# A change to a kernel

A Trainium2 kernel in raw Bass. Each change is traced through the code before it is run; then its result is given, and at the end why.

## The inputs

From the reference program:

~~~python
kernel_name = 'mk_adj_ffn_d1_adj_r2_70d53b'
~~~

The reference program's inputs, by name, type and shape:

~~~text
x: float32 [16, 512, 128]
adj: float32 [16, 512, 512]
L0_gnn_w_se: float32 [3, 128]
L0_gnn_b_se: float32 [3]
L0_gnn_conv1_w: float32 [128, 128, 1]
L0_gnn_bn1_g: float32 [128]
L0_gnn_bn1_b: float32 [128]
L0_gnn_bn1_m: float32 [128]
L0_gnn_bn1_v: float32 [128]
L0_gnn_conv2_w: float32 [128, 128, 17]
L0_gnn_bn2_g: float32 [128]
L0_gnn_bn2_b: float32 [128]
L0_gnn_bn2_m: float32 [128]
L0_gnn_bn2_v: float32 [128]
L0_gnn_w_msg: float32 [128, 128]
L0_gnn_b_msg: float32 [128]
L0_gnn_w_ih: float32 [384, 256]
L0_gnn_b_ih: float32 [384]
L0_gnn_w_hh: float32 [384, 128]
L0_gnn_b_hh: float32 [384]
L0_ffn_gamma: float32 [128]
L0_ffn_beta: float32 [128]
L0_ffn_Wr: float32 [128, 8]
L0_ffn_br: float32 [8]
L0_ffn_W1: float32 [8, 128, 256]
L0_ffn_b1: float32 [8, 256]
L0_ffn_W2: float32 [8, 256, 128]
L0_ffn_b2: float32 [8, 128]
~~~

## The kernel

This version passes the check below. Parts that the changes do not touch are left out, as marked.

~~~python
from contextlib import ExitStack
import numpy as np
import concourse.bass as bass
from concourse import mybir
F32 = mybir.dt.float32
F32R = mybir.dt.float32r
U32 = mybir.dt.uint32
ALU = mybir.AluOpType
ACT = mybir.ActivationFunctionType
P = 128
GRAPHS = 16
NODES = 512
NT = NODES // P
TAPS = 17
PAD = TAPS // 2
EXPERTS = 8
HALVES = 2
EPS = 1e-5
LAG = 2
PARTS = 3
SLOTS = 4
RINGS = 3
SE, CONV1, MSG = 0, 1, 2
CONV_A = 3
TAPS_A = (TAPS + 1) // 2
CONV_B = CONV_A + TAPS_A
TAPS_B = TAPS // 2
IH = CONV_B + TAPS_B
HH = IH + 6
W1 = HH + 3
W2 = W1 + 16
BLOCKS = W2 + 16
CONV_S = BLOCKS
WCOLS = BLOCKS * P
HALF = NODES // 2
PADDED = NODES + 2 * PAD
K_U, K_V, K_B2 = 0, 1, 2
K_BLOCKS = K_B2 + 1
(V_G1, V_G2, V_V1, V_V2, V_B1, V_B2, V_M1, V_M2, V_IH, V_HH, V_GAMMA, V_BETA, V_SE, V_EB1, V_BR, V_BM,
 V_WR) = (0, 1, 2, 3, 4, 5, 6, 7, 8, 11, 14, 15, 16, 17, 33, 33 + EXPERTS, 34 + EXPERTS)
VCOLS = V_WR + EXPERTS
D_SC1, D_SC2, D_BI1, D_BI2, D_R, D_Z = range(6)
C_ID = 0
C_GU = C_ID + P
C_GV = C_GU + 1
C_IOTA = C_GV + 1
C_HALF = C_IOTA + EXPERTS
CCOLS = C_HALF + NT
def constants():
    c = np.zeros((P, CCOLS), np.float32)
    c[:, C_ID:C_ID + P] = np.eye(P)
    for r in range(4):
        c[32 * r:32 * r + 32, C_GU] = 0.0 if r < 2 else -1.0
        c[32 * r:32 * r + 32, C_GV] = 0.0 if r % 2 == 0 else -1.0
    c[:, C_IOTA:C_IOTA + EXPERTS] = np.arange(EXPERTS)
    c[:, C_HALF:C_HALF + NT] = -0.5
    return c
def selections():
    k = np.zeros((P, K_BLOCKS, P), np.float32)
    for r in range(4):
        for i in range(3):
            for src in (0, 32):
                k[src + i, K_U, 32 * r + i] = -2.0
                k[src + i, K_V, 32 * r + i] = 1.0
            for src in (64, 96):
                k[src + i, K_U, 32 * r + 3] = 1.0
                k[src + i, K_V, 32 * r + 4] = 1.0
        k[3, K_U, 32 * r + 4] = 1.0
        k[3, K_V, 32 * r + 3] = 1.0
    return k
def gnn_moe(nc, x, adj_t, weights, stacks, vectors, consts, w_rows, out):
    x_v = x.rearrange("g (t p) d -> g p t d", p=P)
    adj_v = adj_t.rearrange("g (t p) n -> g p t n", p=P)
    out_v = out.rearrange("g (t p) d -> g p t d", p=P)
    with ExitStack() as ctx:
        def sb(name, shape, dt=F32):
            return ctx.enter_context(nc.sbuf_tensor(name, shape, dt))
        def under(name, shape, dt=F32):
            with nc.sbuf_tensor(name, shape, dt) as tensor:
                return tensor
        def bank(name):
            return ctx.enter_context(nc.psum_tensor(name, [P, 512], F32))
        def sem(name):
            return ctx.enter_context(nc.semaphore(name))
# ... lines 85 to 87 left out
        vec = sb("vec", [P, VCOLS])
        dv = sb("dv", [P, 8])
        cst = sb("cst", [P, CCOLS])
        sel = sb("sel", [P, K_BLOCKS * P], F32R)
        b2_s = sel[:, K_B2 * P:(K_B2 + 1) * P]
        ge = w_raw[:, 0:SLOTS * NODES].rearrange("p (s n) -> p s n", s=SLOTS)
        hw = w_raw[:, SLOTS * NODES:].rearrange("p (s n) -> p s n", s=SLOTS)
        x_ln = sb("x_ln", [P, NT, P])
# ... lines 96 to 109 left out
        cv_h = sb("cv_h", [P, 3, PADDED // 2], F32R)
        cv_l = sb("cv_l", [P, 3, PADDED // 2], F32R)
        both = sb("both", [P, HALF])
        s_s = sb("s_s", [P, NODES], F32R)
        msg_h = sb("msg_h", [P, NT, P], F32R)
        msg_l = sb("msg_l", [P, NT, P], F32R)
        a_l = under("a_l", [P, NT, NODES], F32R)
        ex = sb("ex", [P, NT, NODES])
        s_f, msg_f, y_s = (ex[:, j, :] for j in range(1, NT))
        a_h = sb("a_h", [P, NT, NODES], F32R)
        xc_h = sb("xc_h", [P, NODES], F32R)
        xc_l = sb("xc_l", [P, NODES], F32R)
        nm_h = sb("nm_h", [P, NODES], F32R)
        nm_l = sb("nm_l", [P, NODES], F32R)
        u_s, v_s = nm_h, nm_l
        tr = sb("tr", [P, NODES])
        tz = sb("tz", [P, NODES])
        gr = sb("gr", [P, NODES])
# ... lines 128 to 143 left out
        hot = sb("hot", [P, NT, 2, EXPERTS])
        w_tok = sb("w_tok", [P, NT, P])
        wT_s = sb("wT_s", [P, NODES], F32R)
        stage = under("stage", [P, (9 + K_BLOCKS + 16) * P])
        hw_h = sb("hw_h", [P, RINGS * HALVES, NODES], F32R)
        hw_l = sb("hw_l", [P, RINGS * HALVES, NODES], F32R)
        o_s = sb("o_s", [P, NT, P])
        xn = o_s
        parts = {
            "first": (SE, 3, w_raw[:, (TAPS + TAPS_B) * P:(TAPS + TAPS_B + 3) * P]),
            "conv_s": (CONV_S, TAPS_B, w_raw[:, TAPS * P:(TAPS + TAPS_B) * P]),
            "conv_a": (CONV_A, TAPS_A, w_raw[:, 0:TAPS_A * P]),
            "conv_b": (CONV_B, TAPS_B, w_raw[:, TAPS_A * P:TAPS * P]),
            "gates": (IH, 9, stage[:, 0:9 * P]),
            "w1": (W1, 16, stage[:, (9 + K_BLOCKS) * P:]),
            "w2": (W2, 16, w_raw[:, 0:16 * P]),
        }
        stacks_raw = stage[:, 9 * P:(9 + K_BLOCKS) * P]
        G0, G1, G2, H0, H1, Y, C2, M = (bank(n) for n in ("G0", "G1", "G2", "H0", "H1", "Y", "C2", "M"))
        HB = (H0, H1)
        DIST = (G1, G2, G1, G2)
        w_loaded, w_hi_done, w_lo_done = (
            {name: sem(f"{what}_{name}") for name in parts} for what in ("w_loaded", "w_hi", "w_lo"))
        vec_loaded, cst_loaded = sem("vec_loaded"), sem("cst_loaded")
        conv_summed = sem("conv_summed")
        zeroed = sem("zeroed")
        stacked = sem("stacked")
        sel_loaded, sel_done = sem("sel_loaded"), sem("sel_done")
        dv_step, dv_pow = sem("dv_step"), sem("dv_pow")
        x_ln_loaded, x_res_loaded, adj_loaded, out_stored = map(
            sem, ("x_ln_loaded", "x_res_loaded", "adj_loaded", "out_stored"))
        w_stored = sem("w_stored")
        wb_loaded = [sem(f"wb_loaded{i}") for i in range(2)]
        pe_xnT, pe_xT, pe_conv1, pe_s, pe_msg, pe_router, pe_uv, pe_dist, pe_wT, pe_conv2, pe_msgT = map(
            sem, ("pe_xnT", "pe_xT", "pe_conv1", "pe_s", "pe_msg", "pe_router", "pe_uv", "pe_dist", "pe_wT",
                  "pe_conv2", "pe_msgT"))
        pe_conv_s = sem("pe_conv_s")
        pe_h, pe_y, pe_nmp, pe_r, pe_z, pe_n, pe_outT, pe_yT = map(
            sem, ("pe_h", "pe_y", "pe_nmp", "pe_r", "pe_z", "pe_n", "pe_outT", "pe_yT"))
        xnT_f32, xlT_f32, h1_f32, s_f32, msg_f32, msg_hi, gap_tanh, uv_hi, exp_done, wT_hi = map(
            sem, ("xnT_f32", "xlT_f32", "h1_f32", "s_f32", "msg_f32", "msg_hi", "gap_tanh", "uv_hi",
                  "exp_done", "wT_hi"))
        both_f32, wT_f32 = sem("both_f32"), sem("wT_f32")
        gelu_done, hw_hi, xc_hi, nmp_hi, r_tanh, z_tanh, n_tanh, y_copied = map(
            sem, ("gelu_done", "hw_hi", "xc_hi", "nmp_hi", "r_tanh", "z_tanh", "n_tanh", "y_copied"))
        ln1_step, xl_ready, ln2_step, xn_ready, x1_ready, x1_kept = map(
            sem, ("ln1_step", "xl_ready", "ln2_step", "xn_ready", "x1_ready", "x1_kept"))
        xnT_hi, xnT_split, xlT_hi, xlT_split, odd_hi, odd_split, s_hi, s_split, msg_split = map(
            sem, ("xnT_hi", "xnT_split", "xlT_hi", "xlT_split", "odd_hi", "odd_split", "s_hi", "s_split", "msg_split"))
        xlT_kept, rt_step, uv_split, wT_split, a_prod, a_hi, xc_pre, xc_split, hw_f32 = map(
            sem, ("xlT_kept", "rt_step", "uv_split", "wT_split", "a_prod", "a_hi", "xc_pre", "xc_split", "hw_f32"))
        diff_f32, diff_hi, diff_split = map(sem, ("diff_f32", "diff_hi", "diff_split"))
# ... lines 196 to 200 left out
        def hi(block, width=P):
            return w_hi[:, block * P:block * P + width]
        def lo(block, width=P):
            return w_lo[:, block * P:block * P + width]
        def is_graph(g, n):
            return isinstance(g, int) and g == n
        def wait_split(engine, f, n):
            if not is_graph(f, GRAPHS - 1):
                engine.wait_ge(hw_lo, 16 * f + n + 1)
            elif n % 2:
                engine.wait_ge(hw_lo_dve, n // 2 + 1)
            else:
                engine.wait_ge(hw_lo, 16 * f + n // 2 + 1)
        def hidden_bank(e, h, gnn):
            return (G1, C2)[h] if not gnn and e >= 2 and e % 2 == 0 else HB[h]
        def run(engine, iteration):
            iteration(0, True, False, False, True)
            iteration(1, True, True, False, True)
            iteration(2, True, True, True, True)
            with engine.Fori(3, GRAPHS - 1) as g:
                iteration(g, True, True, True, True)
            iteration(GRAPHS - 1, True, True, True, False)
            iteration(GRAPHS, False, True, True, False)
            iteration(GRAPHS + 1, False, False, True, False)
        block = ctx.enter_context(nc.Block())
        @block.sync
        def _(sp):
            def load(name):
                first, blocks, raw = parts[name]
                sp.dma_start(raw, weights[:, first * P:(first + blocks) * P]).then_inc(w_loaded[name], 16)
            sp.dma_start(x_ln[:], x_v[0]).then_inc(x_ln_loaded, 16)
            sp.dma_start(vec[:], vectors).then_inc(vec_loaded, 16)
            sp.dma_start(cst[:], consts).then_inc(cst_loaded, 16)
            for name in ("first", "conv_a", "conv_b"):
                load(name)
            sp.dma_start(stacks_raw, stacks).then_inc(sel_loaded, 16)
            sp.dma_start(adj[:], adj_v[0]).then_inc(adj_loaded, 16)
            load("gates")
            load("w1")
            sp.wait_ge(w_lo_done["conv_a"], 1)
            sp.wait_ge(w_lo_done["conv_b"], 1)
            load("w2")
            def broadcast(f, e):
                sp.wait_ge(hw_f32, 16 * f + 2 * (e - 2) + 2)
                sp.dma_start(wb[:, e % 2, :], w_rows[e:e + 1, :].broadcast_to([P, NODES])).then_inc(wb_loaded[e % 2], 16)
            def iteration(g, gnn, tail, ffn, more):
                d, f = g - 1, g - 2
# ... lines 248 to 278 left out
        def _(pe):
            ident = cst[:, C_ID:C_ID + P]
            def product(psum, w, rhs_h, rhs_l, start=True, stop=True):
                pe.matmul(psum, hi(w), rhs_h, start=start, stop=False)
                pe.matmul(psum, hi(w), rhs_l, start=False, stop=False)
                return pe.matmul(psum, lo(w), rhs_h, start=False, stop=stop)
            def transposes(psum, tile):
                for t in range(NT):
                    last = pe.transpose(psum[:, t * P:(t + 1) * P], tile[:, t * P:(t + 1) * P], ident)
                return last
            def flat(tile):
                return tile[:, :, :].rearrange("p t d -> p (t d)")
            def conv_sum(a, b):
                for i in range(a, b):
                    w = CONV_S + i if i < TAPS_B else CONV_A + i
                    last = product(C2[:, 0:HALF], w, cv_h[:, 2, i:i + HALF], cv_l[:, 2, i:i + HALF],
                                   start=(i == 0), stop=(i == TAPS_A - 1))
                if b == TAPS_A:
                    last.then_inc(pe_conv_s, 1)
            def conv_diff(a, b):
                for k in range(a, b):
                    h, i = divmod(k, TAPS_A)
                    last = product(C2[:, h * HALF:(h + 1) * HALF], CONV_A + k, cv_h[:, h, i:i + HALF],
                                   cv_l[:, h, i:i + HALF], start=(i == 0), stop=(k in (TAPS_A - 1, TAPS - 1)))
                if b == TAPS:
                    last.then_inc(pe_conv2, 1)
            def dist(j):
                pe.matmul(DIST[j][:], u_s[:, j * P:(j + 1) * P], v_s[:], start=True, stop=True).then_inc(pe_dist, 1)
            def hidden(f, e, gnn):
                before = 1 if gnn or e < 2 else 2
                for h in range(HALVES):
                    if e >= before and (gnn or e != 2):
                        pe.wait_ge(gelu_done, 16 * f + 2 * (e - before) + h + 1)
                    product(hidden_bank(e, h, gnn)[:], W1 + 2 * e + h, xnT_h[:], xnT_l[:]).then_inc(pe_h, 1)
            def normalized(d):
                pe.wait_ge(xn_ready, d + 1)
                transposes(G0, flat(xn)).then_inc(pe_xnT, 1)
            def second(f, e):
                if e == 0:
                    pe.wait_ge(wT_split, f + 1)
                    if not is_graph(f, 0):
                        pe.wait_ge(final_done, f)
                    pe.matmul(Y[:], b2_s, wT_s[:], start=True, stop=False)
                for h in range(HALVES):
                    wait_split(pe, f, 2 * e + h)
                    slot = (e % RINGS) * HALVES + h
                    last = product(Y[:], W2 + 2 * e + h, hw_h[:, slot, :], hw_l[:, slot, :], start=False,
                                   stop=(e == EXPERTS - 1 and h == 1))
                last.then_inc(pe_y, 1)
            def iteration(g, gnn, tail, ffn, more):
# ... lines 329 to 344 left out
                if tail:
                    pe.wait_ge(gru_step, 3 * d + 3)
                    transposes(G2, gr).then_inc(pe_outT, 1)
                if gnn:
                    conv_sum(5, TAPS_A)
                if ffn:
                    hidden(f, 2, gnn)
                    second(f, 0)
                if is_graph(g, 0):
                    pe.wait_ge(sel_done, 1)
                if is_graph(g, 2):
                    pe.wait_ge(stacked, 1)
                if gnn:
                    pe.wait_ge(s_split, g + 1)
                    pe.matmul(G1[:], sel[:, K_U * P:(K_U + 1) * P], s_s[:], start=True, stop=True)
                    if tail:
                        pe.wait_ge(x1_ready, d + 1)
                    pe.matmul(G2[:], sel[:, K_V * P:(K_V + 1) * P], s_s[:], start=True, stop=True).then_inc(pe_uv, 1)
                    pe.wait_ge(msg_f32, g + 1)
                    pe.wait_ge(h1_f32, g + 1)
                    for t in range(NT):
                        last = pe.transpose(M[:, t * P:(t + 1) * P], msg_f[:, t * P:(t + 1) * P], ident)
                    last.then_inc(pe_msgT, 1)
                if ffn:
                    hidden(f, 3, gnn)
# ... lines 370 to 375 left out
                if ffn:
                    second(f, 1)
                if gnn:
                    pe.wait_ge(uv_split, g + 1)
                    dist(0)
                    dist(1)
                    conv_diff(4, 7)
                if tail and gnn:
                    normalized(d)
# ... lines 385 to 427 left out
                if gnn:
# ... lines 429 to 432 left out
                    product(G1[:], IH + 1, xc_h[:], xc_l[:], start=False, stop=False)
                    product(G1[:], IH + 4, nm_h[:], nm_l[:], start=False).then_inc(pe_z, 1)
                if ffn:
                    hidden(f, 7, gnn)
                    second(f, 5)
                if tail:
                    pe.wait_ge(rt_step, ROUTER_STEPS * d + ROUTER_STEPS)
                    if gnn:
                        pe.wait_ge(r_tanh, g + 1)
                    if is_graph(d, 0):
                        pe.wait_ge(zeroed, 2)
                    transposes(G2, flat(w_tok)).then_inc(pe_wT, 1)
                if gnn:
                    product(G0[:], HH + 2, xlT_h[:], xlT_l[:])
                if more:
# ... lines 448 to 450 left out
                    else:
                        pe.wait_ge(msg_split, g + 1)
                    transposes(M, flat(xl)).then_inc(pe_xT, 1)
                if gnn:
# ... lines 455 to 477 left out
        def _(act):
            def w_hi_part(name):
                first, blocks, raw = parts[name]
                if name == "conv_s":
                    act.wait_ge(conv_summed, 1)
                else:
                    act.wait_ge(w_loaded[name], 16)
                nc.scalar.copy(w_hi[:, first * P:(first + blocks) * P], raw).then_inc(w_hi_done[name], 1)
            def gelu(f, e, gnn):
                for h in range(HALVES):
                    n = 2 * e + h
                    act.wait_ge(pe_h, 16 * f + n + 1)
                    if n >= SLOTS:
                        act.wait_ge(hw_f32, 16 * f + n - SLOTS + 1)
                    nc.scalar.activation(ge[:, n % SLOTS, :], hidden_bank(e, h, gnn)[:], ACT.Gelu,
                                         bias=vec[:, V_EB1 + n:V_EB1 + n + 1]).then_inc(gelu_done, 1)
            def hidden_hi(f, e):
                for h in range(HALVES):
                    n = 2 * e + h
                    act.wait_ge(hw_f32, 16 * f + n + 1)
                    if e >= RINGS and h == 0:
                        act.wait_ge(pe_y, EXPERTS * f + e - RINGS + 1)
                    nc.scalar.copy(hw_h[:, (e % RINGS) * HALVES + h, :], hw[:, n % SLOTS, :]).then_inc(hw_hi, 1)
            def iteration(g, gnn, tail, ffn, more):
# ... lines 502 to 520 left out
                if gnn:
                    act.wait_ge(pe_conv_s, g + 1)
                    nc.scalar.activation(both[:], C2[:, 0:HALF], ACT.Identity, scale=dv[:, D_SC2:D_SC2 + 1],
                                         bias=dv[:, D_BI2:D_BI2 + 1]).then_inc(both_f32, 1)
                if ffn:
                    gelu(f, 2, gnn)
                if gnn:
                    act.wait_ge(pe_uv, g + 1)
                    nc.scalar.copy(u_s[:], G1[:])
                    nc.scalar.copy(v_s[:], G2[:]).then_inc(uv_hi, 1)
                    act.wait_ge(pe_msgT, g + 1)
                    nc.scalar.copy(msg_h[:, :, :].rearrange("p t d -> p (t d)"), M[:]).then_inc(msg_hi, 1)
                if ffn:
                    hidden_hi(f, 2)
# ... lines 535 to 537 left out
                if gnn:
                    for j in range(NT):
                        act.wait_ge(pe_dist, NT * g + j + 1)
                        nc.scalar.activation(ex[:, j, :], DIST[j][:], ACT.Exp, scale=-1.0).then_inc(exp_done, 1)
                if is_graph(g, 0):
                    w_hi_part("w1")
                if is_graph(g, 1):
# ... lines 545 to 547 left out
                if tail:
                    act.wait_ge(pe_xnT, d + 1)
                    nc.scalar.activation(xnT[:], G0[:], ACT.Identity, scale=vec[:, V_GAMMA:V_GAMMA + 1],
                                         bias=vec[:, V_BETA:V_BETA + 1]).then_inc(xnT_f32, 1)
# ... lines 552 to 590 left out
                if ffn:
                    act.wait_ge(pe_y, EXPERTS * f + EXPERTS)
                    nc.scalar.copy(y_s, Y[:]).then_inc(y_copied, 1)
            w_hi_part("first")
            act.wait_ge(pe_xT, 1)
            nc.scalar.copy(xlT[:], M[:]).then_inc(xlT_f32, 1)
            for name in ("conv_s", "conv_a"):
                w_hi_part(name)
            act.wait_ge(sel_loaded, 16)
            nc.scalar.copy(sel[:], stacks_raw).then_inc(sel_done, 1)
            for name in ("conv_b", "gates"):
                w_hi_part(name)
            act.wait_ge(vec_loaded, 16)
            act.wait_ge(dv_step, 5)
            run(act, iteration)
        @block.gpsimd
        def _(pool):
            def w_lo_part(name):
                first, blocks, raw = parts[name]
                cols = slice(first * P, (first + blocks) * P)
                pool.wait_ge(w_hi_done[name], 1)
                nc.gpsimd.tensor_tensor(w_lo[:, cols], raw, w_hi[:, cols].bitcast(F32),
                                        ALU.subtract).then_inc(w_lo_done[name], 1)
            def iteration(g, gnn, tail, ffn, more):
                d, f = g - 1, g - 2
                def hidden_lo(e):
                    for h in range(1 if is_graph(f, GRAPHS - 1) else HALVES):
                        n = 2 * e + h
                        slot = (e % RINGS) * HALVES + h
                        pool.wait_ge(hw_hi, 16 * f + n + 1)
                        nc.gpsimd.tensor_tensor(hw_l[:, slot, :], hw[:, n % SLOTS, :],
                                                hw_h[:, slot, :].bitcast(F32), ALU.subtract).then_inc(hw_lo, 1)
# ... lines 623 to 657 left out
                        hidden_lo(e)
            nc.gpsimd.memset(h1[:, 0:PAD], 0.0)
            nc.gpsimd.memset(h1[:, PAD + NODES:], 0.0).then_inc(zeroed, 1)
            nc.gpsimd.memset(w_tok[:], 0.0).then_inc(zeroed, 1)
            pool.wait_ge(cst_loaded, 16)
            pool.wait_ge(dv_step, 1)
            nc.gpsimd.tensor_tensor(dv[:, 6:8], dv[:, 6:8], cst[:, C_HALF:C_HALF + 2], ALU.pow).then_inc(dv_pow, 1)
            pool.wait_ge(ln1_step, 3)
            nc.gpsimd.tensor_tensor(rs[:], ve[:], cst[:, C_HALF:C_HALF + NT], ALU.pow).then_inc(ln1_rstd, 1)
            pool.wait_ge(w_loaded["conv_a"], 16)
            pool.wait_ge(w_loaded["conv_b"], 16)
            nc.gpsimd.tensor_tensor(parts["conv_s"][2], parts["conv_a"][2][:, 0:TAPS_B * P], parts["conv_b"][2],
                                    ALU.add).then_inc(conv_summed, 1)
            w_lo_part("conv_b")
            w_lo_part("gates")
            run(pool, iteration)
        @block.vector
        def _(dve):
            def w_lo_part(name):
                first, blocks, raw = parts[name]
                cols = slice(first * P, (first + blocks) * P)
                dve.wait_ge(w_hi_done[name], 1)
                nc.vector.tensor_tensor(w_lo[:, cols], raw, w_hi[:, cols].bitcast(F32),
                                        ALU.subtract).then_inc(w_lo_done[name], 1)
            def v2(tile):
                return tile[:, :, :].rearrange("p t d -> p (t d)")
            def split(src, dst_h, dst_l, hi_done, lo_done, g):
                nc.vector.tensor_copy(dst_h, src).then_inc(hi_done, 1)
                dve.wait_ge(hi_done, g + 1)
                nc.vector.tensor_tensor(dst_l, src, dst_h.bitcast(F32), ALU.subtract).then_inc(lo_done, 1)
            def stack(tile, src, pattern):
                return nc.vector.scalar_tensor_tensor(out=tile[:], in0=tile[:].bitcast(F32),
                                                      scalar=cst[:, pattern:pattern + 1], in1=src,
                                                      op0=ALU.mult, op1=ALU.add)
            def carry_wait():
                nc.vector.memset(spare[:], 0.0)
            def statistics(src, step, g, scale, bias):
                for t in range(NT):
                    last = nc.vector.bn_stats(st[:, t, :], src[:, t, :])
                last.then_inc(step, 1)
                dve.wait_ge(step, 3 * g + 1)
                carry_wait()
                for t in range(NT):
                    last = nc.vector.bn_aggr(mv[:, t, :], st[:, t, :])
                last.then_inc(step, 1)
                dve.wait_ge(step, 3 * g + 2)
                nc.vector.tensor_scalar(ve[:], mv[:, :, 1], scale, bias, ALU.mult, ALU.add).then_inc(step, 1)
            def normalize(dst, src, rstd_done, ready, g):
                dve.wait_ge(rstd_done, g + 1)
                for t in range(NT):
                    last = nc.vector.tensor_scalar(dst[:, t, :], src[:, t, :], mv[:, t, 0:1], rs[:, t:t + 1],
                                                   ALU.subtract, ALU.mult)
                last.then_inc(ready, 1)
            def router_steps(d):
                done = [0]
                def step(instruction):
                    done[0] += 1
                    instruction.then_inc(rt_step, 1)
                    dve.wait_ge(rt_step, ROUTER_STEPS * d + done[0])
# ... lines 717 to 748 left out
            def weigh(f, e):
                for h in range(HALVES):
                    n = 2 * e + h
                    dve.wait_ge(gelu_done, 16 * f + n + 1)
                    if h == 0:
                        dve.wait_ge(wb_loaded[e % 2], 64 * f + 16 * (e // 2) + 16)
                    if n >= SLOTS:
                        wait_split(dve, f, n - SLOTS)
                    nc.vector.tensor_tensor(hw[:, n % SLOTS, :], ge[:, n % SLOTS, :], wb[:, e % 2, :],
                                            ALU.mult).then_inc(hw_f32, 1)
                if is_graph(f, GRAPHS - 1):
                    n = 2 * e + 1
                    slot = (e % RINGS) * HALVES + 1
                    dve.wait_ge(hw_hi, 16 * f + n + 1)
                    nc.vector.tensor_tensor(hw_l[:, slot, :], hw[:, n % SLOTS, :], hw_h[:, slot, :].bitcast(F32),
                                            ALU.subtract).then_inc(hw_lo_dve, 1)
            def iteration(g, gnn, tail, ffn, more):
                d, f = g - 1, g - 2
                def differences():
                    if tail and ffn:
                        dve.wait_ge(w_stored, 16 * f + 16)
                    nc.vector.tensor_tensor(diff[:, 0, :], h1[:, 0:PADDED:2], h1[:, 1:PADDED:2], ALU.subtract)
                    nc.vector.tensor_tensor(diff[:, 1, :], h1[:, 2:PADDED + 2:2], h1[:, 1:PADDED:2],
                                            ALU.subtract).then_inc(diff_f32, 1)
                    dve.wait_ge(diff_f32, g + 1)
                    split(diff[:], cv_h[:, 0:2, :], cv_l[:, 0:2, :], diff_hi, diff_split, g)
                if tail:
                    choose, weights_of = router_steps(d)
                if gnn:
                    dve.wait_ge(h1_f32, g + 1)
                    split(h1[:, 1:PADDED:2], cv_h[:, 2, :], cv_l[:, 2, :], odd_hi, odd_split, g)
                    dve.wait_ge(s_f32, g + 1)
                    nc.vector.tensor_copy(s_s[:], s_f).then_inc(s_hi, 1)
                    dve.wait_ge(s_hi, g + 1)
                    stack(s_s, s_f, C_GV).then_inc(s_split, 1)
                    if not ffn:
                        differences()
                if ffn:
                    weigh(f, 0)
                    weigh(f, 1)
                if tail:
# ... lines 790 to 797 left out
                    nc.vector.tensor_tensor(v2(x1), v2(x_res), G2[:], ALU.add).then_inc(x1_ready, 1)
                    dve.wait_ge(x1_ready, d + 1)
                    statistics(x1, ln2_step, d, 1.0 + EPS, EPS * EPS)
                if ffn:
                    if gnn:
                        differences()
                    weigh(f, 2)
                if gnn:
                    dve.wait_ge(uv_hi, g + 1)
                    stack(u_s, G1[:], C_GU)
                    stack(v_s, G2[:], C_GV).then_inc(uv_split, 1)
                    dve.wait_ge(msg_hi, g + 1)
                    nc.vector.tensor_tensor(v2(msg_l), M[:], v2(msg_h).bitcast(F32),
                                            ALU.subtract).then_inc(msg_split, 1)
                if tail:
                    if ffn and not is_graph(f, 0):
# ... lines 814 to 862 left out
                    split(xnT[:], xnT_h[:], xnT_l[:], xnT_hi, xnT_split, d)
                if tail:
                    dve.wait_ge(wT_hi, d + 1)
                    stack(wT_s, G2[:], C_GV).then_inc(wT_split, 1)
                if more:
                    dve.wait_ge(xlT_f32, g + 2)
                    split(xlT[:], xlT_h[:], xlT_l[:], xlT_hi, xlT_split, g + 1)
                if gnn:
                    dve.wait_ge(pe_n, g + 1)
                    dve.wait_ge(gate_step, 3 * g + 1)
                    nc.vector.scalar_tensor_tensor(out=tr[:], in0=G0[:], scalar=vec[:, V_HH + 2:V_HH + 3], in1=tr[:],
                                                   op0=ALU.add, op1=ALU.mult).then_inc(gate_step, 1)
                    dve.wait_ge(gate_step, 3 * g + 2)
                    nc.vector.tensor_tensor(tr[:], tr[:], C2[:], ALU.add).then_inc(gate_step, 1)
                if gnn:
# ... lines 878 to 884 left out
                    nc.vector.scalar_tensor_tensor(out=gr[:], in0=gr[:], scalar=0.5, in1=nn[:], op0=ALU.mult,
                                                   op1=ALU.add).then_inc(gru_step, 1)
                if ffn:
                    dve.wait_ge(pe_yT, f + 1)
                    kept = x1_keep if tail else x1
                    if not tail:
                        dve.wait_ge(out_stored, 16 * f)
                    nc.vector.tensor_tensor(v2(o_s), v2(kept), Y[:], ALU.add).then_inc(final_done, 1)
            dve.wait_ge(vec_loaded, 16)
            nc.vector.tensor_scalar(dv[:, 6:8], vec[:, V_V1:V_V2 + 1], EPS, None, ALU.add).then_inc(dv_step, 1)
            nc.vector.tensor_tensor(dv[:, D_R:D_Z + 1], vec[:, V_IH:V_IH + 2], vec[:, V_HH:V_HH + 2],
                                    ALU.add).then_inc(dv_step, 1)
            dve.wait_ge(dv_step, 2)
            nc.vector.tensor_scalar(dv[:, D_R:D_Z + 1], dv[:, D_R:D_Z + 1], 0.5, None, ALU.mult)
            dve.wait_ge(dv_pow, 1)
            nc.vector.tensor_tensor(dv[:, D_SC1:D_SC2 + 1], vec[:, V_G1:V_G2 + 1], dv[:, 6:8],
                                    ALU.mult).then_inc(dv_step, 1)
            dve.wait_ge(dv_step, 3)
            nc.vector.tensor_tensor(dv[:, D_BI1:D_BI2 + 1], vec[:, V_M1:V_M2 + 1], dv[:, D_SC1:D_SC2 + 1],
# ... lines 904 to 913 left out
            split(xlT[:], xlT_h[:], xlT_l[:], xlT_hi, xlT_split, 0)
            w_lo_part("conv_s")
            w_lo_part("conv_a")
            dve.wait_ge(sel_done, 1)
            nc.vector.scalar_tensor_tensor(out=b2_s, in0=b2_s.bitcast(F32), scalar=cst[:, C_GU:C_GU + 1],
                                           in1=stacks_raw[:, K_B2 * P:(K_B2 + 1) * P], op0=ALU.mult, op1=ALU.add).then_inc(stacked, 1)
            dve.wait_ge(zeroed, 1)
            run(dve, iteration)
ROUTER_GAP = 3
ROUTER_STEPS = 8
def kernel(**inputs):
# ... lines 925 to 927 left out
    g = {k.removeprefix("L0_gnn_"): v for k, v in a.items()}
    e = {k.removeprefix("L0_ffn_"): v for k, v in a.items()}
    w = np.zeros((P, WCOLS), np.float32)
    k = selections()
    def put(block, value):
        w[:value.shape[0], block * P:block * P + value.shape[1]] = value
    for r in range(4):
        w[:, SE * P + 32 * r:SE * P + 32 * r + 3] = g["w_se"].T
        k[32 * r:32 * r + EXPERTS, K_B2] = e["b2"]
    put(CONV1, g["conv1_w"][:, :, 0].T)
    put(MSG, g["w_msg"].T)
    for tap in range(TAPS):
# ... lines 940 to 956 left out
        v[:, V_HH + gate] = g["b_hh"][gate * P:(gate + 1) * P]
    v[:, V_GAMMA] = e["gamma"]
    v[:, V_BETA] = e["beta"]
    for r in range(4):
        v[32 * r:32 * r + 3, V_SE] = g["b_se"]
        v[32 * r + 3, V_SE] = 1.0
    for n in range(EXPERTS):
        for h in range(HALVES):
            v[:, V_EB1 + 2 * n + h] = e["b1"][n, h * P:(h + 1) * P]
# ... lines 966 to 968 left out
    arrays = {
        "x": np.ascontiguousarray(a["x"]),
        "adj_t": np.ascontiguousarray(a["adj"].transpose(0, 2, 1)),
        "weights": w,
        "stacks": k.reshape(P, K_BLOCKS * P),
        "vectors": v,
        "consts": constants(),
    }
    nc = bacc.Bacc("TRN2", target_bir_lowering=False, num_devices=1)
    args = [nc.dram_tensor(n, t.shape, F32, kind="ExternalInput").ap() for n, t in arrays.items()]
    w_rows = nc.dram_tensor("w_rows", (EXPERTS, NODES), F32, kind="Internal").ap()
    out = nc.dram_tensor("out", a["x"].shape, F32, kind="ExternalOutput").ap()
# ... lines 981 to 984 left out
~~~

## The check

Each version is built for the chip and then run in the instruction-level simulator with its race detector on. The run must end, and the outputs must be finite and agree with the reference within bounds. A version can fail by a data race, a semaphore race, a deadlock, NaN or inf, wrong values, a read of memory that it has not written, or a refusal by the build. The simulator fills memory that was never written with NaN and refuses most reads of bytes that still belong to an earlier tile.

## Change 1, to the kernel above

~~~diff
--- before.py
+++ after.py
@@ -13,6 +13,8 @@
 NT = NODES // P
 TAPS = 17
 PAD = TAPS // 2
+SPACE = 3
+S_ROWS = [0, SPACE, 2 * SPACE, 3 * SPACE, 64, 64 + SPACE, 96, 96 + SPACE]
 EXPERTS = 8
 HALVES = 2
 EPS = 1e-5
@@ -34,8 +36,6 @@
 WCOLS = BLOCKS * P
 HALF = NODES // 2
 PADDED = NODES + 2 * PAD
-K_U, K_V, K_B2 = 0, 1, 2
-K_BLOCKS = K_B2 + 1
 (V_G1, V_G2, V_V1, V_V2, V_B1, V_B2, V_M1, V_M2, V_IH, V_HH, V_GAMMA, V_BETA, V_SE, V_EB1, V_BR, V_BM,
  V_WR) = (0, 1, 2, 3, 4, 5, 6, 7, 8, 11, 14, 15, 16, 17, 33, 33 + EXPERTS, 34 + EXPERTS)
 VCOLS = V_WR + EXPERTS
@@ -43,7 +43,9 @@
 C_ID = 0
 C_GU = C_ID + P
 C_GV = C_GU + 1
-C_IOTA = C_GV + 1
+C_DU = C_GV + 1
+C_DV = C_DU + 1
+C_IOTA = C_DV + 1
 C_HALF = C_IOTA + EXPERTS
 CCOLS = C_HALF + NT
 def constants():
@@ -52,23 +54,15 @@
     for r in range(4):
         c[32 * r:32 * r + 32, C_GU] = 0.0 if r < 2 else -1.0
         c[32 * r:32 * r + 32, C_GV] = 0.0 if r % 2 == 0 else -1.0
+    for i in range(SPACE):
+        c[[2 * SPACE + i, 3 * SPACE + i], C_DU] = -1.0
+        c[[SPACE + i, 3 * SPACE + i], C_DV] = -1.0
+        c[2 * 32 + SPACE + i, C_DU] = -1.0
+        c[3 * 32 + SPACE + i, C_DV] = -1.0
     c[:, C_IOTA:C_IOTA + EXPERTS] = np.arange(EXPERTS)
     c[:, C_HALF:C_HALF + NT] = -0.5
     return c
-def selections():
-    k = np.zeros((P, K_BLOCKS, P), np.float32)
-    for r in range(4):
-        for i in range(3):
-            for src in (0, 32):
-                k[src + i, K_U, 32 * r + i] = -2.0
-                k[src + i, K_V, 32 * r + i] = 1.0
-            for src in (64, 96):
-                k[src + i, K_U, 32 * r + 3] = 1.0
-                k[src + i, K_V, 32 * r + 4] = 1.0
-        k[3, K_U, 32 * r + 4] = 1.0
-        k[3, K_V, 32 * r + 3] = 1.0
-    return k
-def gnn_moe(nc, x, adj_t, weights, stacks, vectors, consts, w_rows, out):
+def gnn_moe(nc, x, adj_t, weights, b2_rows, vectors, consts, w_rows, out):
     x_v = x.rearrange("g (t p) d -> g p t d", p=P)
     adj_v = adj_t.rearrange("g (t p) n -> g p t n", p=P)
     out_v = out.rearrange("g (t p) d -> g p t d", p=P)
@@ -88,8 +82,7 @@
         vec = sb("vec", [P, VCOLS])
         dv = sb("dv", [P, 8])
         cst = sb("cst", [P, CCOLS])
-        sel = sb("sel", [P, K_BLOCKS * P], F32R)
-        b2_s = sel[:, K_B2 * P:(K_B2 + 1) * P]
+        b2_s = sb("b2_s", [P, P], F32R)
         ge = w_raw[:, 0:SLOTS * NODES].rearrange("p (s n) -> p s n", s=SLOTS)
         hw = w_raw[:, SLOTS * NODES:].rearrange("p (s n) -> p s n", s=SLOTS)
         x_ln = sb("x_ln", [P, NT, P])
@@ -110,7 +103,8 @@
         cv_h = sb("cv_h", [P, 3, PADDED // 2], F32R)
         cv_l = sb("cv_l", [P, 3, PADDED // 2], F32R)
         both = sb("both", [P, HALF])
-        s_s = sb("s_s", [P, NODES], F32R)
+        u_s = sb("u_s", [P, NODES], F32R)
+        v_s = sb("v_s", [P, NODES], F32R)
         msg_h = sb("msg_h", [P, NT, P], F32R)
         msg_l = sb("msg_l", [P, NT, P], F32R)
         a_l = under("a_l", [P, NT, NODES], F32R)
@@ -121,7 +115,6 @@
         xc_l = sb("xc_l", [P, NODES], F32R)
         nm_h = sb("nm_h", [P, NODES], F32R)
         nm_l = sb("nm_l", [P, NODES], F32R)
-        u_s, v_s = nm_h, nm_l
         tr = sb("tr", [P, NODES])
         tz = sb("tz", [P, NODES])
         gr = sb("gr", [P, NODES])
@@ -144,7 +137,7 @@
         hot = sb("hot", [P, NT, 2, EXPERTS])
         w_tok = sb("w_tok", [P, NT, P])
         wT_s = sb("wT_s", [P, NODES], F32R)
-        stage = under("stage", [P, (9 + K_BLOCKS + 16) * P])
+        stage = under("stage", [P, (10 + 16) * P])
         hw_h = sb("hw_h", [P, RINGS * HALVES, NODES], F32R)
         hw_l = sb("hw_l", [P, RINGS * HALVES, NODES], F32R)
         o_s = sb("o_s", [P, NT, P])
@@ -155,10 +148,10 @@
             "conv_a": (CONV_A, TAPS_A, w_raw[:, 0:TAPS_A * P]),
             "conv_b": (CONV_B, TAPS_B, w_raw[:, TAPS_A * P:TAPS * P]),
             "gates": (IH, 9, stage[:, 0:9 * P]),
-            "w1": (W1, 16, stage[:, (9 + K_BLOCKS) * P:]),
+            "w1": (W1, 16, stage[:, 10 * P:]),
             "w2": (W2, 16, w_raw[:, 0:16 * P]),
         }
-        stacks_raw = stage[:, 9 * P:(9 + K_BLOCKS) * P]
+        b2_raw = stage[:, 9 * P:10 * P]
         G0, G1, G2, H0, H1, Y, C2, M = (bank(n) for n in ("G0", "G1", "G2", "H0", "H1", "Y", "C2", "M"))
         HB = (H0, H1)
         DIST = (G1, G2, G1, G2)
@@ -166,16 +159,16 @@
             {name: sem(f"{what}_{name}") for name in parts} for what in ("w_loaded", "w_hi", "w_lo"))
         vec_loaded, cst_loaded = sem("vec_loaded"), sem("cst_loaded")
         conv_summed = sem("conv_summed")
-        zeroed = sem("zeroed")
+        zeroed, rows_set = sem("zeroed"), sem("rows_set")
         stacked = sem("stacked")
-        sel_loaded, sel_done = sem("sel_loaded"), sem("sel_done")
+        b2_loaded, b2_hi = sem("b2_loaded"), sem("b2_hi")
         dv_step, dv_pow = sem("dv_step"), sem("dv_pow")
         x_ln_loaded, x_res_loaded, adj_loaded, out_stored = map(
             sem, ("x_ln_loaded", "x_res_loaded", "adj_loaded", "out_stored"))
         w_stored = sem("w_stored")
         wb_loaded = [sem(f"wb_loaded{i}") for i in range(2)]
-        pe_xnT, pe_xT, pe_conv1, pe_s, pe_msg, pe_router, pe_uv, pe_dist, pe_wT, pe_conv2, pe_msgT = map(
-            sem, ("pe_xnT", "pe_xT", "pe_conv1", "pe_s", "pe_msg", "pe_router", "pe_uv", "pe_dist", "pe_wT",
+        pe_xnT, pe_xT, pe_conv1, pe_s, pe_msg, pe_router, pe_dist, pe_wT, pe_conv2, pe_msgT = map(
+            sem, ("pe_xnT", "pe_xT", "pe_conv1", "pe_s", "pe_msg", "pe_router", "pe_dist", "pe_wT",
                   "pe_conv2", "pe_msgT"))
         pe_conv_s = sem("pe_conv_s")
         pe_h, pe_y, pe_nmp, pe_r, pe_z, pe_n, pe_outT, pe_yT = map(
@@ -188,8 +181,8 @@
             sem, ("gelu_done", "hw_hi", "xc_hi", "nmp_hi", "r_tanh", "z_tanh", "n_tanh", "y_copied"))
         ln1_step, xl_ready, ln2_step, xn_ready, x1_ready, x1_kept = map(
             sem, ("ln1_step", "xl_ready", "ln2_step", "xn_ready", "x1_ready", "x1_kept"))
-        xnT_hi, xnT_split, xlT_hi, xlT_split, odd_hi, odd_split, s_hi, s_split, msg_split = map(
-            sem, ("xnT_hi", "xnT_split", "xlT_hi", "xlT_split", "odd_hi", "odd_split", "s_hi", "s_split", "msg_split"))
+        xnT_hi, xnT_split, xlT_hi, xlT_split, odd_hi, odd_split, msg_split = map(
+            sem, ("xnT_hi", "xnT_split", "xlT_hi", "xlT_split", "odd_hi", "odd_split", "msg_split"))
         xlT_kept, rt_step, uv_split, wT_split, a_prod, a_hi, xc_pre, xc_split, hw_f32 = map(
             sem, ("xlT_kept", "rt_step", "uv_split", "wT_split", "a_prod", "a_hi", "xc_pre", "xc_split", "hw_f32"))
         diff_f32, diff_hi, diff_split = map(sem, ("diff_f32", "diff_hi", "diff_split"))
@@ -233,7 +226,7 @@
             sp.dma_start(cst[:], consts).then_inc(cst_loaded, 16)
             for name in ("first", "conv_a", "conv_b"):
                 load(name)
-            sp.dma_start(stacks_raw, stacks).then_inc(sel_loaded, 16)
+            sp.dma_start(b2_raw, b2_rows).then_inc(b2_loaded, 16)
             sp.dma_start(adj[:], adj_v[0]).then_inc(adj_loaded, 16)
             load("gates")
             load("w1")
@@ -318,7 +311,7 @@
                     pe.wait_ge(wT_split, f + 1)
                     if not is_graph(f, 0):
                         pe.wait_ge(final_done, f)
-                    pe.matmul(Y[:], b2_s, wT_s[:], start=True, stop=False)
+                    pe.matmul(Y[:], b2_s[:], wT_s[:], start=True, stop=False)
                 for h in range(HALVES):
                     wait_split(pe, f, 2 * e + h)
                     slot = (e % RINGS) * HALVES + h
@@ -350,16 +343,9 @@
                 if ffn:
                     hidden(f, 2, gnn)
                     second(f, 0)
-                if is_graph(g, 0):
-                    pe.wait_ge(sel_done, 1)
                 if is_graph(g, 2):
                     pe.wait_ge(stacked, 1)
                 if gnn:
-                    pe.wait_ge(s_split, g + 1)
-                    pe.matmul(G1[:], sel[:, K_U * P:(K_U + 1) * P], s_s[:], start=True, stop=True)
-                    if tail:
-                        pe.wait_ge(x1_ready, d + 1)
-                    pe.matmul(G2[:], sel[:, K_V * P:(K_V + 1) * P], s_s[:], start=True, stop=True).then_inc(pe_uv, 1)
                     pe.wait_ge(msg_f32, g + 1)
                     pe.wait_ge(h1_f32, g + 1)
                     for t in range(NT):
@@ -376,8 +362,12 @@
                 if ffn:
                     second(f, 1)
                 if gnn:
+                    if is_graph(g, 0):
+                        pe.wait_ge(rows_set, 1)
                     pe.wait_ge(uv_split, g + 1)
                     dist(0)
+                    if tail:
+                        pe.wait_ge(x1_ready, d + 1)
                     dist(1)
                     conv_diff(4, 7)
                 if tail and gnn:
@@ -525,9 +515,10 @@
                 if ffn:
                     gelu(f, 2, gnn)
                 if gnn:
-                    act.wait_ge(pe_uv, g + 1)
-                    nc.scalar.copy(u_s[:], G1[:])
-                    nc.scalar.copy(v_s[:], G2[:]).then_inc(uv_hi, 1)
+                    act.wait_ge(s_f32, g + 1)
+                    nc.scalar.copy(u_s[0:96, :], s_f[0:96, :])
+                    nc.scalar.copy(v_s[0:64, :], s_f[0:64, :])
+                    nc.scalar.copy(v_s[96:P, :], s_f[96:P, :]).then_inc(uv_hi, 1)
                     act.wait_ge(pe_msgT, g + 1)
                     nc.scalar.copy(msg_h[:, :, :].rearrange("p t d -> p (t d)"), M[:]).then_inc(msg_hi, 1)
                 if ffn:
@@ -538,7 +529,7 @@
                 if gnn:
                     for j in range(NT):
                         act.wait_ge(pe_dist, NT * g + j + 1)
-                        nc.scalar.activation(ex[:, j, :], DIST[j][:], ACT.Exp, scale=-1.0).then_inc(exp_done, 1)
+                        nc.scalar.activation(ex[:, j, :], DIST[j][:], ACT.Exp, scale=2.0).then_inc(exp_done, 1)
                 if is_graph(g, 0):
                     w_hi_part("w1")
                 if is_graph(g, 1):
@@ -596,8 +587,8 @@
             nc.scalar.copy(xlT[:], M[:]).then_inc(xlT_f32, 1)
             for name in ("conv_s", "conv_a"):
                 w_hi_part(name)
-            act.wait_ge(sel_loaded, 16)
-            nc.scalar.copy(sel[:], stacks_raw).then_inc(sel_done, 1)
+            act.wait_ge(b2_loaded, 16)
+            nc.scalar.copy(b2_s[:], b2_raw).then_inc(b2_hi, 1)
             for name in ("conv_b", "gates"):
                 w_hi_part(name)
             act.wait_ge(vec_loaded, 16)
@@ -685,9 +676,9 @@
                 nc.vector.tensor_copy(dst_h, src).then_inc(hi_done, 1)
                 dve.wait_ge(hi_done, g + 1)
                 nc.vector.tensor_tensor(dst_l, src, dst_h.bitcast(F32), ALU.subtract).then_inc(lo_done, 1)
-            def stack(tile, src, pattern):
-                return nc.vector.scalar_tensor_tensor(out=tile[:], in0=tile[:].bitcast(F32),
-                                                      scalar=cst[:, pattern:pattern + 1], in1=src,
+            def stack(tile, src, pattern, a=0, b=P):
+                return nc.vector.scalar_tensor_tensor(out=tile[a:b, :], in0=tile[a:b, :].bitcast(F32),
+                                                      scalar=cst[a:b, pattern:pattern + 1], in1=src[a:b, :],
                                                       op0=ALU.mult, op1=ALU.add)
             def carry_wait():
                 nc.vector.memset(spare[:], 0.0)
@@ -777,10 +768,6 @@
                 if gnn:
                     dve.wait_ge(h1_f32, g + 1)
                     split(h1[:, 1:PADDED:2], cv_h[:, 2, :], cv_l[:, 2, :], odd_hi, odd_split, g)
-                    dve.wait_ge(s_f32, g + 1)
-                    nc.vector.tensor_copy(s_s[:], s_f).then_inc(s_hi, 1)
-                    dve.wait_ge(s_hi, g + 1)
-                    stack(s_s, s_f, C_GV).then_inc(s_split, 1)
                     if not ffn:
                         differences()
                 if ffn:
@@ -804,8 +791,9 @@
                     weigh(f, 2)
                 if gnn:
                     dve.wait_ge(uv_hi, g + 1)
-                    stack(u_s, G1[:], C_GU)
-                    stack(v_s, G2[:], C_GV).then_inc(uv_split, 1)
+                    stack(u_s, s_f, C_DU, 0, 96)
+                    stack(v_s, s_f, C_DV, 0, 64)
+                    stack(v_s, s_f, C_DV, 96, P).then_inc(uv_split, 1)
                     dve.wait_ge(msg_hi, g + 1)
                     nc.vector.tensor_tensor(v2(msg_l), M[:], v2(msg_h).bitcast(F32),
                                             ALU.subtract).then_inc(msg_split, 1)
@@ -863,7 +851,7 @@
                     split(xnT[:], xnT_h[:], xnT_l[:], xnT_hi, xnT_split, d)
                 if tail:
                     dve.wait_ge(wT_hi, d + 1)
-                    stack(wT_s, G2[:], C_GV).then_inc(wT_split, 1)
+                    stack(wT_s, G2, C_GV).then_inc(wT_split, 1)
                 if more:
                     dve.wait_ge(xlT_f32, g + 2)
                     split(xlT[:], xlT_h[:], xlT_l[:], xlT_hi, xlT_split, g + 1)
@@ -890,6 +878,8 @@
                     if not tail:
                         dve.wait_ge(out_stored, 16 * f)
                     nc.vector.tensor_tensor(v2(o_s), v2(kept), Y[:], ALU.add).then_inc(final_done, 1)
+            nc.vector.memset(u_s[96:P, :].bitcast(F32), -0.5)
+            nc.vector.memset(v_s[64:96, :].bitcast(F32), -0.5).then_inc(rows_set, 1)
             dve.wait_ge(vec_loaded, 16)
             nc.vector.tensor_scalar(dv[:, 6:8], vec[:, V_V1:V_V2 + 1], EPS, None, ALU.add).then_inc(dv_step, 1)
             nc.vector.tensor_tensor(dv[:, D_R:D_Z + 1], vec[:, V_IH:V_IH + 2], vec[:, V_HH:V_HH + 2],
@@ -914,9 +904,8 @@
             split(xlT[:], xlT_h[:], xlT_l[:], xlT_hi, xlT_split, 0)
             w_lo_part("conv_s")
             w_lo_part("conv_a")
-            dve.wait_ge(sel_done, 1)
-            nc.vector.scalar_tensor_tensor(out=b2_s, in0=b2_s.bitcast(F32), scalar=cst[:, C_GU:C_GU + 1],
-                                           in1=stacks_raw[:, K_B2 * P:(K_B2 + 1) * P], op0=ALU.mult, op1=ALU.add).then_inc(stacked, 1)
+            dve.wait_ge(b2_hi, 1)
+            stack(b2_s, b2_raw, C_GU).then_inc(stacked, 1)
             dve.wait_ge(zeroed, 1)
             run(dve, iteration)
 ROUTER_GAP = 3
@@ -928,12 +917,13 @@
     g = {k.removeprefix("L0_gnn_"): v for k, v in a.items()}
     e = {k.removeprefix("L0_ffn_"): v for k, v in a.items()}
     w = np.zeros((P, WCOLS), np.float32)
-    k = selections()
+    b2 = np.zeros((P, P), np.float32)
     def put(block, value):
         w[:value.shape[0], block * P:block * P + value.shape[1]] = value
     for r in range(4):
-        w[:, SE * P + 32 * r:SE * P + 32 * r + 3] = g["w_se"].T
-        k[32 * r:32 * r + EXPERTS, K_B2] = e["b2"]
+        b2[32 * r:32 * r + EXPERTS] = e["b2"]
+    for row in S_ROWS:
+        w[:, SE * P + row:SE * P + row + SPACE] = g["w_se"].T
     put(CONV1, g["conv1_w"][:, :, 0].T)
     put(MSG, g["w_msg"].T)
     for tap in range(TAPS):
@@ -957,9 +947,8 @@
         v[:, V_HH + gate] = g["b_hh"][gate * P:(gate + 1) * P]
     v[:, V_GAMMA] = e["gamma"]
     v[:, V_BETA] = e["beta"]
-    for r in range(4):
-        v[32 * r:32 * r + 3, V_SE] = g["b_se"]
-        v[32 * r + 3, V_SE] = 1.0
+    for row in S_ROWS:
+        v[row:row + SPACE, V_SE] = g["b_se"]
     for n in range(EXPERTS):
         for h in range(HALVES):
             v[:, V_EB1 + 2 * n + h] = e["b1"][n, h * P:(h + 1) * P]
@@ -970,7 +959,7 @@
         "x": np.ascontiguousarray(a["x"]),
         "adj_t": np.ascontiguousarray(a["adj"].transpose(0, 2, 1)),
         "weights": w,
-        "stacks": k.reshape(P, K_BLOCKS * P),
+        "b2_rows": b2,
         "vectors": v,
         "consts": constants(),
     }
~~~

### Trace

1. Hunks in order.
- Constants: adds `SPACE`, `S_ROWS`, columns `C_DU`, `C_DV`; drops `K_*` and `selections`.
- Buffers: `sel` becomes `b2_s` [P,P] F32R; `s_s` goes; `u_s`, `v_s` get their own F32R tiles instead of aliasing `nm_h`, `nm_l`; `stage` shrinks from 28 to 26 blocks; `b2_raw`.
- Semaphores: adds `rows_set`, `b2_loaded`, `b2_hi`; drops `sel_*`, `pe_uv`, `s_hi`, `s_split`.
- SP loads `b2_raw`.
- PE: the two selection matmuls into G1, G2 go; `rows_set` before `dist(0)`; `x1_ready` moves before `dist(1)`.
- ACT: partial copies of `s_f` into `u_s`, `v_s`; Exp scale 2.0; `b2_s` copy.
- DVE: `stack` takes a row range; the `s_s` block goes; three stacks from `s_f`; two memsets of -0.5; `b2_s` stack.
- Host: new row layout of `w_se`, `b_se`; `b2`.

2. Space. Per partition: `sel` 1536 B becomes 512 B, `s_s` 2048 B goes, `u_s` and `v_s` add 4096 B, `cst` adds 8 B: net +1032 B. `stage` shrinks to 13312 B under `hw_h` + `hw_l` (24576 B). The total cannot be formed, since allocations are left out. `w1` is `stage[:, 10*P:]`, 16 blocks, and starts where `b2_raw` ends.

3. Is the product still the distance? The lines that write `s_f` are left out. The old selections read rows 64+i and 96+i with weight 1.0 to build the norm rows, so the passing code holds s in rows 0:64 and s² from row 64 up. `stack` gives tile·pattern + src: pattern 0 leaves the rounded value (hi), pattern -1 leaves lo.
- Rows 0..11: `C_DU` is -1 on 6..11, `C_DV` on 3..5 and 9..11. u is hi, hi, lo, lo and v is hi, lo, hi, lo, which sums to s_i·s_j.
- Rows 12..63: zero weight and zero bias, so they add 0.
- Rows 64..69: u is hi then lo of s_i² (`C_DU` at 67..69), v is -0.5: -0.5|s_i|². Rows 70..95 have u = 0.
- Rows 96..101: v is hi then lo of s_j² (`C_DV` at 99..101), u is -0.5: -0.5|s_j|².

The total is -0.5·d², and scale 2.0 gives exp(-d²), the value the old scale -1.0 gave on d². The values agree.

4. Who first writes each row? `u_s[0:96]` is written by ACT, `u_s[96:P]` by the memset; `v_s[0:64]` and `v_s[96:P]` by ACT, `v_s[64:96]` by the memset. All 128 rows are covered, and the loop never rewrites the memset rows. PE waits `rows_set` ≥ 1 at g=0. The increment sits on the second memset, and the Trainium skill, "PSUM — Partial Sum Buffer", gives the VectorE and ScalarE queues as strict FIFO with engine-attached increments firing on completion. Later graphs follow in PE order. `b2_s` goes `b2_loaded` 16 → copy → `b2_hi` 1 → stack → `stacked` 1, waited at g=2 after `second(0, 0)` has already read it; that read is covered by `wT_split` ≥ 1, raised later on DVE than the stack.

5. Are the new SBUF operands consistent? Each stack has in0, in1 and scalar on the same rows: 0, 0 and 96. The quadrants match, so the hang between differing quadrants cannot start. The third stack follows the second on `v_s` with disjoint rows.

6. Are the memsets legal writers? `u_s` and `v_s` are declared F32R and `dist` feeds them to `pe.matmul` as float32r operands. The memsets write `u_s[96:P, :].bitcast(F32)`, an F32 output into bytes that a float32r matmul consumes. Every other producer printed writes the F32R tile under its own dtype: `out=tile[a:b, :]` in `stack`, `dst_h` and `dst_l` in `split`, `w_lo[:, cols]`. `.bitcast(F32)` appears only on reads. The Trainium skill, "DMA: Bandwidth & Descriptors", treats float32r as a distinct destination type that is reached by a cast. These two lines are the only producers of a float32r matmul operand that skip that conversion. -0.5 is exact, so the numbers are unharmed, but the operand's declared type and its writer's type disagree in a static way. Whether the build checks this, the Trainium skill does not say; the kernel's uniform practice points to a refusal.

7. Waits removed from PE: `sel_done`, `s_split`, `x1_ready` (moved). G1 was first overwritten after `s_split`; now `dist(0)` overwrites it after `uv_split` ≥ g+1. For g=0, 5, 15 this means 1, 6, 16. `uv_split` follows `uv_hi`, which ACT raises after `s_f32` ≥ g+1, so any ACT read of G1 earlier in the iteration is complete. The DVE reads before the stacks are also earlier than `uv_split`. For gnn iterations `hidden_bank` returns `HB`, so G1 carries no expert output. G2 is read by the `x1` add, and `dist(1)` waits `x1_ready` ≥ d+1 (g=1: 1, g=15: 15). That closes G2.

8. Did the M transposes lean on `x1_ready` or `s_split`? They keep `msg_f32` and `h1_f32`. M held `xl` transposed; its printed reader is the ACT copy into `xlT`, which `xlT_split` ties to conv1 and so to `h1_f32`. The in-loop lines are left out.

9. `s_f` is `ex[:, 1, :]`, and its last reader is now the third stack. Exp j=1 overwrites it after `pe_dist` ≥ 4g+2, which follows `uv_split` ≥ g+1 on PE. For g=3: `pe_dist` 14, `uv_split` 4. The stacks are finished by then.

10. Write after read on `u_s`, `v_s` across graphs: ACT's copies at g+1 follow its own Exp j=3 of graph g, which waited `pe_dist` ≥ 4g+4, the last `dist`. The ACT read of `s_f` now has its own `act.wait_ge(s_f32, g + 1)`. DVE lost its `s_f32` wait, but `uv_hi` implies it.

11. Removed DVE block: `differences()` and `weigh(f, 0)` now start without `s_f32`. `differences` reads `h1`, still behind `h1_f32`, and keeps `w_stored`; `weigh` has its own waits. `diff`'s allocation is left out. No removed semaphore name remains in the printed lines, and no wait lacks an incrementer.

12. Weighing. The arithmetic closes in step 3, coverage in step 4, and the ordering in steps 7 to 11. The 1032 B of growth is a small open risk, also at build time. The one suspicion left standing is step 6: F32-typed memsets into operands of a float32r matmul. It does not depend on schedule and would be met before simulation. If the build accepts it, the riskiest access is `dist(1)` into G2, closed by `pe.wait_ge(x1_ready, d + 1)`, and the run passes. The forecast is a refusal by the build.

Verdict before the run: the build refuses it (chance of passing: 40 in 100).

### Result

The version passed the check.

## Why change 1 passed

A near version failed with a data race:

~~~text
RaceCondition: Serialization hazard (Pool instruction with Q7 core 6 writing SBUF partitions 96-111 then Pool instruction with Q7 core 0 writing SBUF partitions 96-111): the earlier instruction is Pool instruction #6 and engine Pool is only synchronized with Pool instructions through #4 when the current instruction issues; two Q7 cores both reading, or both writing, the same 16 SBUF partitions at the same time can corrupt data and hang the Pool engine (seen on trn2 hardware). Make the Pool engine wait for the earlier instruction's completion before it issues the current one.
Earlier instruction:
[cut]
~~~

From that version to this one:

~~~diff
--- before.py
+++ after.py
@@ -160,5 +160,5 @@
         vec_loaded, cst_loaded = sem("vec_loaded"), sem("cst_loaded")
         conv_summed = sem("conv_summed")
-        zeroed = sem("zeroed")
+        zeroed, rows_set = sem("zeroed"), sem("rows_set")
         stacked = sem("stacked")
         b2_loaded, b2_hi = sem("b2_loaded"), sem("b2_hi")
@@ -364,5 +364,5 @@
                 if gnn:
                     if is_graph(g, 0):
-                        pe.wait_ge(zeroed, 2)
+                        pe.wait_ge(rows_set, 1)
                     pe.wait_ge(uv_split, g + 1)
                     dist(0)
@@ -431,5 +431,5 @@
                         pe.wait_ge(r_tanh, g + 1)
                     if is_graph(d, 0):
-                        pe.wait_ge(zeroed, 3)
+                        pe.wait_ge(zeroed, 2)
                     transposes(G2, flat(w_tok)).then_inc(pe_wT, 1)
                 if gnn:
@@ -650,6 +650,4 @@
             nc.gpsimd.memset(h1[:, 0:PAD], 0.0)
             nc.gpsimd.memset(h1[:, PAD + NODES:], 0.0).then_inc(zeroed, 1)
-            nc.gpsimd.memset(u_s[96:P, :].bitcast(F32), -0.5)
-            nc.gpsimd.memset(v_s[64:96, :].bitcast(F32), -0.5).then_inc(zeroed, 1)
             nc.gpsimd.memset(w_tok[:], 0.0).then_inc(zeroed, 1)
             pool.wait_ge(cst_loaded, 16)
@@ -881,4 +879,6 @@
                         dve.wait_ge(out_stored, 16 * f)
                     nc.vector.tensor_tensor(v2(o_s), v2(kept), Y[:], ALU.add).then_inc(final_done, 1)
+            nc.vector.memset(u_s[96:P, :].bitcast(F32), -0.5)
+            nc.vector.memset(v_s[64:96, :].bitcast(F32), -0.5).then_inc(rows_set, 1)
             dve.wait_ge(vec_loaded, 16)
             nc.vector.tensor_scalar(dv[:, 6:8], vec[:, V_V1:V_V2 + 1], EPS, None, ALU.add).then_inc(dv_step, 1)
~~~

The riskiest new lines are the two one-time fills of the constant rows, `u_s[96:P, :]` and `v_s[64:96, :]`.

The near version issued them on GpSimd among the prologue memsets, with no wait between them. The message names two Pool writes to partitions 96-111, from Q7 core 6 and then core 0. The printed part, which is cut, does not name the pair. Of the two fills that the repair moves, only the `u_s[96:P, :]` memset writes those partitions. The other party is likely `nc.gpsimd.memset(h1[:, PAD + NODES:], 0.0)`, which covers all 128 partitions and stands just before it.

The rule comes from the message: two Q7 cores writing the same 16 partitions at once can corrupt data and hang Pool, so the later instruction must wait for the earlier one's completion. The Trainium skill, "GPSIMD Engine Reference", says consecutive Pool instructions are no barrier between cores.

The passing version puts both fills on VectorE and orders them with `then_inc(rows_set, 1)` and `pe.wait_ge(rows_set, 1)` before `dist(0)`. The Pool memsets that remain, on `h1` and `w_tok`, all span 128 partitions, so each partition range likely keeps one core. G2 stays safe through `pe.wait_ge(x1_ready, d + 1)` before `dist(1)`. The chip was not run.

The trace in hindsight. Step 6 went wrong. It admitted "Whether the build checks this, the Trainium skill does not say", then concluded that "the kernel's uniform practice points to a refusal". Step 12 made that the forecast. A builder check was assumed from habit alone. The cited passage on float32r concerns casts during a DMA. The step had itself noted that -0.5 is exact, and the `.bitcast(F32)` view on those two writes keeps 4-byte elements at the same addresses. With steps 3, 4 and 7 to 11 finding no fault in the printed lines, no printed line supported a refusal. The build accepted the memsets, and no second fault was named.

No step asked why the fills sit on VectorE rather than beside the Pool memsets, which is what the near version shows to matter. These counts stand on recount: +1032 B, 13312 B for `stage`, and `pe_dist` 14 at g=3.

To carry over. When a change adds a fill of part of the partitions, check which engine issues it and what neighbours it there: on GpSimd, a write starting at partition 96 likely needs a wait on the preceding full-height write. A `.bitcast(F32)` memset of an exact constant into a float32r matmul operand built and passed here, so a departure from a kernel's habit is not by itself grounds for forecasting a refusal.
